# A change to a kernel

A Trainium2 kernel in raw Bass for eight cores. Each change is traced through the code before it is run; then its result is given, and at the end why.

## The inputs

From the reference program:

~~~python
kernel_name = 'mk_prb_d1_jaxref_4096_321ca8'
def setup_inputs(seed: int = 0):
    np.random.seed(seed)
    _w = jnp.asarray
    def _L0_attn_setup():
        import jax, jax.numpy as jnp
        import numpy as np
        H = 4096
        NH = 32
        QR = 1536
        KVR = 512
        RD = 64
        ND = 128
        VD = 128
        QK = RD + ND
        EPS = 1e-06
        THETA = 10000.0
        B, S = (2, 1024)
        def rmsnorm(x, w):
            norm = jnp.sqrt(jnp.sum(x * x, axis=-1, keepdims=True)) * x.shape[-1] ** (-0.5)
            return x / (norm + EPS) * w
        def rope_cos_sin(seq_len):
            inv_freq = 1.0 / THETA ** (jnp.arange(0, RD, 2, dtype=jnp.float32) / RD)
            t = jnp.arange(seq_len, dtype=jnp.float32)
            freqs = jnp.outer(t, inv_freq)
            emb = jnp.concatenate([freqs, freqs], -1)
            return (jnp.cos(emb), jnpp_cos_sin_dummy() if False else jnp.sin(emb))
        def rotate_half(x):
            x1, x2 = jnp.split(x, 2, axis=-1)
            return jnp.concatenate([-x2, x1], axis=-1)
        key = jax.random.key(seed)
        ks = jax.random.split(key, 8)
        sc = 0.02
        return {'hidden_states': jax.random.normal(ks[0], (B, S, H), jnp.float32), 'w_qa': jax.random.normal(ks[1], (H, QR), jnp.float32) * sc, 'g_qa': jnp.ones((QR,), jnp.float32), 'w_qb': jax.random.normal(ks[2], (QR, NH * QK), jnp.float32) * sc, 'w_kva': jax.random.normal(ks[3], (H, KVR + RD), jnp.float32) * sc, 'g_kva': jnp.ones((KVR,), jnp.float32), 'w_kvb': jax.random.normal(ks[4], (KVR, NH * (ND + VD)), jnp.float32) * sc, 'w_o': jax.random.normal(ks[5], (NH * VD, H), jnp.float32) * sc}
    _L0_attn_in = _L0_attn_setup()
    def _L0_ffn_setup():
        import jax, jax.numpy as jnp
        import numpy as np
        OUT, IN, RANK = (4096, 4096, 1024)
        B, T = (4, 4096)
        key = jax.random.key(seed)
        kx, ku, ks, kv = jax.random.split(key, 4)
        x = jax.random.normal(kx, (B, T, IN), dtype=jnp.float32)
        U = jax.random.normal(ku, (OUT, RANK), dtype=jnp.float32) / np.sqrt(OUT)
        S = jax.random.uniform(ks, (RANK,), dtype=jnp.float32, minval=0.1, maxval=10.0)
        S = jnp.sort(S)[::-1]
        V = jax.random.normal(kv, (IN, RANK), dtype=jnp.float32) / np.sqrt(IN)
        return {'x': x, 'U': U, 'S': S, 'V': V}
    _L0_ffn_in = _L0_ffn_setup()
    _d = {
        "L0_attn_hidden_states": _L0_attn_in["hidden_states"],
        "L0_attn_w_qa": _L0_attn_in["w_qa"],
        "L0_attn_g_qa": _L0_attn_in["g_qa"],
        "L0_attn_w_qb": _L0_attn_in["w_qb"],
        "L0_attn_w_kva": _L0_attn_in["w_kva"],
        "L0_attn_g_kva": _L0_attn_in["g_kva"],
        "L0_attn_w_kvb": _L0_attn_in["w_kvb"],
        "L0_attn_w_o": _L0_attn_in["w_o"],
        "L0_ffn_U": _L0_ffn_in["U"],
        "L0_ffn_S": _L0_ffn_in["S"],
        "L0_ffn_V": _L0_ffn_in["V"],
    }
    _x0 = _d["L0_attn_hidden_states"]
    _d["L0_attn_hidden_states"] = jax.random.normal(jax.random.fold_in(jax.random.key(seed), 1), (2, 4096, 4096), dtype=_x0.dtype)
    del _x0
    return _d
~~~

## The kernel

This version passes the check below. Parts that the changes do not touch are left out, as marked.

~~~python
import math
import numpy as np
from contextlib import ExitStack
import concourse.bass as bass
import concourse.mybir as mybir
from concourse.bass_utils import run_bass_kernel_spmd
F32 = mybir.dt.float32
BF16 = mybir.dt.bfloat16
AF = mybir.ActivationFunctionType
ALU = mybir.AluOpType
AX = mybir.AxisListType
D, QR, KVR, NH, RANK = 4096, 1536, 512, 32, 1024
TO, TB = 1024, 4096
RD, ND, VD = 64, 128, 128
DC, QRC, KVC, RC = D // 128, QR // 128, KVR // 128, RANK // 128
TSB, TSO, NQC, KS, NJ = TB // 128, TO // 128, TO // 512, TB // 128, D // 512
KVW, HW, KW = KVR + RD, ND + RD, ND + VD
EPS_LN, EPS_RMS = 1e-5, 1e-6
SCALE = (ND + RD) ** (-0.5)
NW = QRC + RC
NSTR = 3
NSLOT = TSO + NSTR
NP0 = 3
WP, XP = 8, 4
KVH = 290
KVP = 2 * KVH
SC = 16
def build_program():
    nc = bass.Bass("TRN2", target_bir_lowering=False)
    def din(name, shape):
        return nc.dram_tensor(name, list(shape), F32, kind="ExternalInput").ap()
    xb = din("xb", (TSB, 128, DC * 128))
    x = din("x", (TO, D))
    wcols = din("wcols", (NW, 128, DC * 128))
    gs = din("gs", (128, QRC + RC))
    w_qb = din("w_qb", (QR, NH * HW))
    w_kva = din("w_kva", (128, DC * KVW))
    g_kva = din("g_kva", (KVR,))
    w_kvb = din("w_kvb", (KVR, NH * KW))
    w_o = din("w_o", (NJ, 128, NH * 512))
    uT_in = din("uT", (NJ, 128, RC * 512))
    tabs = din("tabs", (128, TSB * 128))
    ident = din("ident", (128, 128))
    perm2 = din("perm2", (128, 128))
# ... lines 45 to 47 left out
    out = nc.dram_tensor("out", [TO, D], F32, kind="ExternalOutput").ap()
    oT_st = nc.dram_tensor("oT_st", [NH, 128, TO], BF16, kind="Internal").ap()
    with ExitStack() as top:
        E = top.enter_context
        def sem(name):
            return E(nc.semaphore(name))
        def at(name, shape, dt, kb):
            return nc.alloc_sbuf_tensor_at(name, shape, dt, offset=16512 + int(kb * 1024))
# ... lines 56 to 68 left out
        NCONST = len(const_vals) + 5
# ... lines 70 to 80 left out
        qsq = [at("qsq0", [128, 512], BF16, 36.53125), at("qsq1", [128, 512], BF16, 37.53125)]
        w_kva_bf = at("w_kva_bf", [128, DC * KVP], BF16, 46.53125)
        u = at("u", [128, KVP], F32, 82.8125)
        kvn_bf = [at(f"kvn_bf{j}", [128, KVR + 128], BF16, 85.125 + 1.25 * j) for j in range(2)]
        stat = at("stat", [128, 32], F32, 87.625)
        ropa = at("ropa", [128, RD], F32, 87.75)
        ropb = at("ropb", [128, RD], F32, 88)
        kd_a = at("kd_a", [128, 128], BF16, 88.25)
        tab = k_cnT[:, (KVC - 1) * TB:KVC * TB]
        X = at("X", [128, NSLOT * DC * 128], BF16, 90.53125)
        sqx = [at(f"sqx{i}", [128, SC * 128], F32, 178.53125 + 8 * i) for i in range(2)]
        wcol = [at(f"wcol{i}", [128, DC * 128], BF16, (178.53125, 186.53125, 154.53125, 162.53125)[i])
                for i in range(4)]
        sqs = [at(f"sqs{i}", [128, 128], F32, 88.5 + 0.5 * i) for i in range(3)]
        mrB = at("mrB", [128, 2 * TO], F32, 194.53125)
        g_kvaB = at("g_kvaB", [128, KVR], F32, 202.53125)
        cwB = at("cwB", [128, KVP], F32, 204.53125)
        knopeT = [at("knopeT0", [128, TB], BF16, 154.53125), at("knopeT1", [128, TB], BF16, 90.53125)]
        V1h = [at("V1h0", [128, TB], BF16, 162.53125), at("V1h1", [128, TB], BF16, 98.53125)]
        PT = [at(f"PT{i}", [128, 1024], BF16, 106.53125 + 2 * i) for i in range(4)]
        qnopeT = [at(f"qnopeT{i}", [128, TO], BF16, 114.53125 + 2 * i) for i in range(2)]
        qropeM = [at(f"qropeM{i}", [128, TO], BF16, 118.53125 + 2 * i) for i in range(2)]
        qr = at("qr", [128, TO], BF16, 122.53125)
# ... lines 104 to 116 left out
        wqr = [at(f"wqr{i}", [128, QRC * 128], BF16, 173.53125 + 8 * i) for i in range(2)]
        wkvb = [at(f"wkvb{i}", [128, KVC * KW], BF16, 176.53125 + 8 * i) for i in range(2)]
        oTs = [at(f"oTs{i}", [128, TO], BF16, 194.53125 + 2 * i) for i in range(2)]
        oTq = at("oTq", [128, 12 * TO], BF16, 46.53125)
        oTk = at("oTk", [128, 16 * TO], BF16, 2.53125)
        oTc = at("oTc", [128, 2 * TO], BF16, 34.53125)
        wo_buf = [at("wo0", [128, NH * 512], BF16, 154.53125), at("wo1", [128, NH * 512], BF16, 90.53125)]
        uT = [at("uT0", [128, RC * 512], BF16, 186.53125), at("uT1", [128, RC * 512], BF16, 122.53125)]
        xres = [at(f"xres{i}", [128, 512], F32, 130.53125 + 2 * i) for i in range(2)]
        stage = [at(f"stage{i}", [128, 512], F32, 134.53125 + 2 * i) for i in range(2)]
        s_ps = [E(nc.psum_tensor(f"sps{i}", [128, 1024], F32)) for i in range(2)]
        av_ps = [E(nc.psum_tensor(f"avps{i}", [128, 512], F32)) for i in range(2)]
        f_both = E(nc.psum_tensor("fps", [128, 1024], F32))
        f_ps = [f_both[:, 0:512], f_both[:, 512:1024]]
        kv_ps, kcn_ps, krp_ps, qu_ps = [s_ps[0], s_ps[1], f_both], av_ps[0], av_ps[1], f_ps
        ssq_ps = s_ps[0]
        out_ps = [s_ps[k // 2][:, (k % 2) * 512:(k % 2) * 512 + 512] for k in range(4)]
        v_const, d_const, d_c32 = sem("v_const"), sem("d_const"), sem("d_c32")
        d_tab = [sem(f"d_tab{i}") for i in range(TSB // 8)]
        d_wk = [sem(f"d_wk{i}") for i in range(WP)]
        d_x0 = [sem(f"d_x0_{i}") for i in range(XP)]
        d_x = [sem(f"d_x{i}") for i in range(NSLOT)]
        t_kv, t_cw, v_cw = sem("t_kv"), sem("t_cw"), sem("v_cw")
        v_ssx, v_nm, v_nv, s_sd, v_r, v_u = (sem(n) for n in ("v_ssx", "v_nm", "v_nv", "s_sd", "v_r", "v_u"))
        s_sx, v_sx, v_sa = sem("s_sx"), sem("v_sx"), sem("v_sa")
        v_ssu, s_t1, v_d, v_rd, v_s, v_kvn = (sem(n) for n in ("v_ssu", "s_t1", "v_d", "v_rd", "v_s", "v_kvn"))
        v_krs, v_ro, v_kro, v_dg = sem("v_krs"), sem("v_ro"), sem("v_kro"), sem("v_dg")
        t_kcn, t_krp, s_kct, s_krp, v_cen = sem("t_kcn"), sem("t_krp"), sem("s_kct"), sem("s_krp"), sem("v_cen")
        v_km, v_kda, t_kr2, v_kr2 = sem("v_km"), sem("v_kda"), sem("t_kr2"), sem("v_kr2")
        d_wcol = [sem(f"d_wcol{i}") for i in range(4)]
        d_cq = sem("d_cq")
        t_q, s_sq, v_raw, t_ssq = sem("t_q"), sem("s_sq"), sem("v_raw"), sem("t_ssq")
        s_rt, v_ra, v_re, v_ri, v_rB = sem("s_rt"), sem("v_ra"), sem("v_re"), sem("v_ri"), sem("v_rB")
        t_h, v_h = sem("t_h"), sem("v_h")
        d_wqn = [sem(f"d_wqn{i}") for i in range(2)]
        d_wqr = [sem(f"d_wqr{i}") for i in range(2)]
        d_wkv = [sem(f"d_wkv{i}") for i in range(2)]
# ... lines 154 to 161 left out
        t_v, s_v = sem("t_v"), sem("s_v")
        t_s, s_exp, t_av, v_add = sem("t_s"), sem("s_exp"), sem("t_av"), sem("v_add")
        v_ls, t_l, s_ln, s_rl, v_o = sem("v_ls"), sem("t_l"), sem("s_ln"), sem("s_rl"), sem("v_o")
        d_os = [sem(f"d_os{i}") for i in range(2)]
# ... lines 166 to 171 left out
        t_out, v_out = sem("t_out"), sem("v_out")
        NST = 32
        def adds_done(g):
            return 15 * (g // 16) + max(g % 16, 1)
        def pairs(t):
            return t // 2 + 1
        QUNITS = [(c, hf) for c in range(QRC) for hf in range(NQC)]
        NQU = len(QUNITS)
        def chunk_done(e, i):
            if i < QRC:
                e.wait_ge(t_q, QUNITS.index((i, 1)) + 1)
            else:
                e.wait_ge(t_h, 2 * (i - QRC) + 2)
        def xslot(it):
            return it if it < TSO else TSO + (it - TSO) % NSTR
        def tile_landed(e, it):
            e.wait_ge(d_x[xslot(it)], 16 if it < TSO else 16 * ((it - TSO) // NSTR + 1))
        def table_landed(e, it):
            e.wait_ge(d_tab[it // 8], 16)
        Xv = X[:].rearrange("p (s c n) -> p s c n", s=NSLOT, c=DC)
        def heads_stored(e, n):
            e.wait_ge(d_os[0], 16 * (n // 2))
            e.wait_ge(d_os[1], 16 * (n // 2))
        def store(e, n):
            j, tc, pb = n // TSO, n % TSO, n % 2
            e.wait_ge(v_out, n + 1)
            e.dma_start(out=out[tc * 128:(tc + 1) * 128, j * 512:(j + 1) * 512], in_=stage[pb][:]
                        ).then_inc(d_out[pb], 16)
        def sync_program(e):
            e.wait_ge(d_wk[WP // 2], 16)
            e.dma_start(out=ident_f32[:], in_=ident[:, :]).then_inc(d_c32, 16)
            e.dma_start(out=g_kvaB[:], in_=g_kva[None, :].broadcast_to((128, KVR))).then_inc(d_c32, 16)
            e.dma_start(out=gsT[:], in_=gs[:, :]).then_inc(d_c32, 16)
            for h in range(-1, NH):
                t = h + 1
                if h >= 1 and h % 2 == 0:
                    e.wait_ge(t_s, h * NST)
                    for r in (0, RD):
                        e.dma_start(out=qropeM[1][r:r + RD, :], in_=qrot[RD:2 * RD, :]).then_inc(d_qrb, 16)
                if h == 0:
                    for r in (0, RD):
                        e.dma_start(out=qropeM[1][r:r + RD, :], in_=qrot[RD:2 * RD, :]).then_inc(d_qrb, 16)
                if 1 <= h < NH - 1:
                    e.wait_ge(v_o, 2 * h)
                    e.dma_start(out=oT_st[h - 1, :, :], in_=oTs[(h - 1) % 2][:]).then_inc(d_os[(h - 1) % 2], 16)
                if t < NH and t % 2 == 0:
                    e.wait_ge(v_rot, pairs(t))
                    if h >= 1:
                        e.wait_ge(t_s, h * NST)
                    for r in (0, RD):
                        e.dma_start(out=qropeM[0][r:r + RD, :], in_=qrot[0:RD, :]).then_inc(d_qra, 16)
                if h == NH - 2:
                    e.wait_ge(t_qn, NH * 2)
# ... lines 225 to 238 left out
            for j in range(NJ):
                for tc in range(TSO):
                    n = j * TSO + tc
                    pb = n % 2
                    if n >= 2:
# ... lines 244 to 246 left out
                    if n >= 1:
                        store(e, n - 1)
            store(e, NJ * TSO - 1)
            for pb in range(2):
                e.wait_ge(d_out[pb], 16 * NJ * TSO // 2)
        def gpsimd_program(e):
            wk_dst = w_kva_bf[:].rearrange("p (c m) -> p c m", c=DC)
            WC, XC = DC // WP, DC // XP
            for k in range(WP):
                if k % (WP // XP) == 0:
                    j = k * XP // WP
                    c = slice(XC * j, XC * j + XC)
                    for it in range(NP0):
                        e.dma_start(out=Xv[:, xslot(it), c, :],
                                    in_=xb[it, :, XC * j * 128:(XC * j + XC) * 128].rearrange("p (c n) -> p c n", c=XC)
                                    ).then_inc(d_x0[j], 16)
                c = slice(WC * k, WC * k + WC)
                e.dma_start(out=wk_dst[:, c, 0:KVW],
                            in_=w_kva[:, WC * k * KVW:(WC * k + WC) * KVW].rearrange("p (c m) -> p c m", c=WC)
                            ).then_inc(d_wk[k], 16)
            def tables(g):
                c = slice(g * 8 * 128, (g + 1) * 8 * 128)
                e.dma_start(out=tab[:, c], in_=tabs[:, c]).then_inc(d_tab[g], 16)
            tables(0)
            for it in range(NP0, TSB):
                s = xslot(it)
                if it >= TSO + NSTR:
                    e.wait_ge(t_kv, it - NSTR + 1)
                e.dma_start(out=Xv[:, s, :, :], in_=xb[it, :, :].rearrange("p (c n) -> p c n", c=DC)
                            ).then_inc(d_x[s], 16)
                if it == NP0:
                    e.dma_start(out=ident_bf[:], in_=ident[:, :]).then_inc(d_const, 16)
                    e.dma_start(out=perm2_bf[:], in_=perm2[:, :]).then_inc(d_const, 16)
                    e.dma_start(out=sel_bf[:], in_=sel[:, :]).then_inc(d_const, 16)
                if it in (6, 8, 10):
                    tables(it // 2 - 2)
            def attention_weights(t):
                wb = t % 2
                e.dma_start(out=wkvb[wb][:].rearrange("p (c m) -> p c m", c=KVC),
                            in_=w_kvb[:, t * KW:(t + 1) * KW].rearrange("(c p) m -> p c m", p=128)
                            ).then_inc(d_wkv[wb], 16)
                e.dma_start(out=wqn[wb][:].rearrange("p (c m) -> p c m", c=QRC),
                            in_=w_qb[:, t * HW:t * HW + ND].rearrange("(c p) m -> p c m", p=128)
                            ).then_inc(d_wqn[wb], 16)
            def rotary_weights(k):
                for v in range(2):
                    e.dma_start(out=wqr[k % 2][:].rearrange("p (c m) -> p c m", c=QRC)[:, :, v * 64:v * 64 + 64],
                                in_=w_qb[:, (2 * k + v) * HW + ND:(2 * k + v) * HW + HW].rearrange("(c p) m -> p c m", p=128)
                                ).then_inc(d_wqr[k % 2], 16)
            for i in range(NW):
                if i < 2:
                    e.wait_ge(v_sx, TSB - 1 + i)
                elif i < 4:
                    e.wait_ge(t_kv, TSB - 4 + i)
                if i >= 4:
                    chunk_done(e, i - 4)
                e.dma_start(out=wcol[i % 4][:], in_=wcols[i, :, :]).then_inc(d_wcol[i % 4], 16)
                if i == 8:
                    e.wait_ge(t_kv, TSB)
                    attention_weights(0)
                    rotary_weights(0)
# ... lines 308 to 323 left out
            e.wait_ge(t_v, NH * 8)
            e.wait_ge(t_av, (NH - 1) * NST)
            for k in range(4):
                c = slice(8 * k * 512, (8 * k + 8) * 512)
                e.dma_start(out=wo_buf[0][:, c], in_=w_o[0, :, c]).then_inc(d_wo0[k], 16)
            for j in range(1, NJ):
                wb = j % 2
                if j == 1:
                    e.wait_ge(t_av, NH * NST)
                    e.wait_ge(v_ls, 2 * NH)
                else:
                    e.wait_ge(t_out, (j - 1) * TSO)
                e.dma_start(out=wo_buf[wb][:], in_=w_o[j, :, :]).then_inc(d_wo[wb], 16)
                e.dma_start(out=uT[wb][:], in_=uT_in[j, :, :]).then_inc(d_u[wb], 16)
        def vector_program(e):
            e.memset(ones_bf[:], 1.0).then_inc(v_const, 1)
            e.memset(ones_f32[:], 1.0).then_inc(v_const, 1)
            e.memset(w_kva_bf[:].rearrange("p (c m) -> p c m", c=DC)[:, :, KVW:KVP], 1.0).then_inc(v_const, 1)
            for i, val in enumerate(const_vals):
                e.memset(const_sb[:, i:i + 1], val).then_inc(v_const, 1)
# ... lines 344 to 346 left out
            def chain(it):
                S = 16 * (it % 2)
                nm, ssx, nv, sd, r = (stat[:, S + k:S + k + 1] for k in range(5))
                ssu, t1, d, rd, s = (stat[:, S + k:S + k + 1] for k in range(5, 10))
                sa = stat[:, S + 11:S + 12]
                q = it * 128
                cos = tab[:, q:q + RD]
                sin = tab[:, q + RD:q + 2 * RD]
                kv = kv_ps[it % 3]
                e.wait_ge(t_kv, it + 1)
                if it >= 1:
                    e.wait_ge(v_krs, it)
                e.scalar_tensor_tensor(junk[:, 0:128], kv[:, KVH:KVH + 128], 1.0 / D, ident_f32[:],
                                       ALU.mult, ALU.mult, accum_out=ssx).then_inc(v_ssx, 1)
                e.tensor_scalar(nm, kv[:, 512 + KVW - KVH:512 + KVW - KVH + 1], -1.0 / D, None, ALU.mult
                                ).then_inc(v_nm, 1)
                e.wait_ge(v_ssx, it + 1)
                e.scalar_tensor_tensor(sa, kv[:, KVH + 128:KVH + 129], 1.0 / D, ssx, ALU.mult, ALU.add
                                       ).then_inc(v_sa, 1)
                e.wait_ge(v_sa, it + 1)
                e.wait_ge(v_nm, it + 1)
                e.scalar_tensor_tensor(nv, nm, nm, sa, ALU.mult, ALU.subtract).then_inc(v_nv, 1)
                e.scalar_tensor_tensor(u[:].rearrange("p (b n) -> p b n", b=2),
                                       cwB[:].rearrange("p (b n) -> p b n", b=2), nm,
                                       kv[:].rearrange("p (b n) -> p b n", b=2)[:, :, 0:KVH],
                                       ALU.mult, ALU.add).then_inc(v_u, 1)
                e.wait_ge(v_u, it + 1)
                e.scalar_tensor_tensor(junk[:], u[:, 0:KVR], 1.0, u[:, 0:KVR], ALU.mult, ALU.mult,
                                       accum_out=ssu).then_inc(v_ssu, 1)
                e.wait_ge(s_sd, it + 1)
                e.reciprocal(r, sd).then_inc(v_r, 1)
                e.wait_ge(v_r, it + 1)
                if it < TSO:
                    if it >= 2:
                        e.wait_ge(t_krp, it - 1)
                    e.tensor_scalar(dgm[it % 2][:], ident_f32[:], nm, None, ALU.mult)
                    e.tensor_scalar(dgr[it % 2][:], ident_f32[:], r, None, ALU.mult).then_inc(v_dg, 1)
                table_landed(e, it)
                e.scalar_tensor_tensor(ropa[:], u[:, KVR:KVW], r, cos, ALU.mult, ALU.mult)
                e.scalar_tensor_tensor(ropb[:, 0:32], u[:, KVR + 32:KVW], r, sin[:, 0:32], ALU.mult, ALU.mult)
                e.scalar_tensor_tensor(ropb[:, 32:64], u[:, KVR:KVR + 32], r, sin[:, 32:64], ALU.mult, ALU.mult
                                       ).then_inc(v_ro, 1)
                e.wait_ge(s_t1, it + 1)
                e.tensor_scalar(d, t1, r, EPS_RMS, ALU.mult, ALU.add).then_inc(v_d, 1)
                e.wait_ge(v_d, it + 1)
                e.reciprocal(rd, d).then_inc(v_rd, 1)
                e.wait_ge(v_ro, it + 1)
                if it >= 2:
                    e.wait_ge(t_krp, it - 1)
                kr = kvn_bf[it % 2][:, KVR + RD * (it % 2):KVW + RD * (it % 2)]
                e.tensor_tensor(kr, ropa[:], ropb[:], ALU.add).then_inc(v_kro, 1)
                e.wait_ge(v_rd, it + 1)
                e.tensor_tensor(s, r, rd, ALU.mult).then_inc(v_s, 1)
                e.wait_ge(v_kro, it + 1)
                e.scalar_tensor_tensor(junk[:, 0:RD], kr, 1.0, kr, ALU.mult, ALU.mult,
                                       accum_out=krss[:, it:it + 1]).then_inc(v_krs, 1)
                e.wait_ge(v_s, it + 1)
                e.scalar_tensor_tensor(kvn_bf[it % 2][:, 0:KVR], u[:, 0:KVR], s, g_kvaB[:], ALU.mult, ALU.mult
                                       ).then_inc(v_kvn, 1)
            def square_sums(it):
                e.wait_ge(s_sx, it + 1)
                if it >= 3:
                    e.wait_ge(t_kv, it - 2)
                e.tensor_reduce(sqs[it % 3][:], sqx[it % 2][:].rearrange("p (n c) -> p n c", c=SC), AX.X, ALU.add
                                ).then_inc(v_sx, 1)
            def centre(k):
                e.wait_ge(s_krp, k + 1)
                e.tensor_tensor(Xv[:, k, :, :], Xv[:, k, :, :],
                                mrB[:, k * 128:(k + 1) * 128][:, None, :].broadcast_to((128, DC, 128)),
                                ALU.add).then_inc(v_cen, 1)
            for it in range(NP0):
                square_sums(it)
            e.wait_ge(d_c32, 48)
            e.wait_ge(t_cw, 1)
            e.tensor_copy(cwB[:, 0:KVH], kcn_ps[:, 0:KVH]).then_inc(v_cw, 1)
            e.tensor_copy(cwB[:, KVH:KVP], krp_ps[:, 0:KVH]).then_inc(v_cw, 1)
            e.wait_ge(v_cw, 2)
            for it in range(TSB):
                chain(it)
                if 1 <= it < TSB - 2:
                    square_sums(it + 2)
                if it >= TSO and it % 2 == 0 and it < 3 * TSO:
                    centre((it - TSO) // 2)
            for n, (qrc, hf) in enumerate(QUNITS):
                e.wait_ge(s_sq, n + 1)
                e.tensor_scalar(q_cnT[:, qrc * TO + hf * 512:qrc * TO + hf * 512 + 512], qu_ps[n % 2][:],
                                g_qaT[:, qrc:qrc + 1], None, ALU.mult).then_inc(v_raw, 1)
                if n == 4:
                    e.wait_ge(v_krs, TSB)
                    e.reduce_max(stat[:, 10:11], krss[:], axis=AX.X).then_inc(v_km, 1)
                    e.wait_ge(v_km, 1)
                    e.wait_ge(d_const, 48)
                    e.tensor_scalar(kd_a[:], ident_bf[:], stat[:, 10:11], None, ALU.mult).then_inc(v_kda, 1)
                if n == 8:
                    e.wait_ge(t_kr2, 1)
                    e.reduce_max(grow[:, 8:9], krp_ps[:, 128:256], axis=AX.X).then_inc(v_kr2, 1)
            e.wait_ge(v_kr2, 1)
            def rms(hf):
                c = slice(hf * 512, hf * 512 + 512)
                dev = mrB[:, TO + hf * 512:TO + hf * 512 + 512]
                e.wait_ge(s_rt, hf + 1)
                e.tensor_tensor(rstdB[:, c], rstdB[:, c], dev, ALU.mult).then_inc(v_ra, 1)
                e.wait_ge(v_ra, hf + 1)
                e.tensor_scalar(rstdB[:, c], rstdB[:, c], EPS_RMS, None, ALU.add).then_inc(v_re, 1)
                e.wait_ge(v_re, hf + 1)
                e.reciprocal(rstdB[:, c], rstdB[:, c]).then_inc(v_ri, 1)
                e.wait_ge(v_ri, hf + 1)
                e.tensor_tensor(rstdB[:, c], rstdB[:, c], dev, ALU.mult).then_inc(v_rB, 1)
            for n in range(RC * NQC):
                rc, hf = n // NQC, n % NQC
                e.wait_ge(t_h, n + 1)
                e.scalar_tensor_tensor(h1sT[:, rc * TO + hf * 512:rc * TO + hf * 512 + 512], qu_ps[n % 2][:],
                                       SvT[:, rc:rc + 1], mrB[:, TO + hf * 512:TO + hf * 512 + 512],
                                       ALU.mult, ALU.mult).then_inc(v_h, 1)
                if 1 <= n <= 2:
                    rms(n - 1)
            e.wait_ge(v_rB, 2)
            def row_sum(g):
                p, a = g % 16, acc[g // 16 % 2]
                e.wait_ge(s_exp, g + 1)
                if p == 1:
                    if g >= 32:
# ... lines 469 to 479 left out
            def head_out(f):
                h, qc = f // 2, f % 2
                e.wait_ge(s_rl, f + 1)
                e.wait_ge(t_av, (f + 1) * 16)
                if qc == 0 and h >= 2:
                    e.wait_ge(d_os[h % 2], 16 * (h // 2))
                e.tensor_tensor(oTs[h % 2][:, qc * 512:qc * 512 + 512], av_ps[qc][:], rl[:], ALU.mult
                                ).then_inc(v_o, 1)
            for h in range(-1, NH):
                t = h + 1
                for i in range(NST):
                    if i == 5 and h >= 1:
                        head_out(2 * h - 1)
                    if i == 21 and h >= 0:
                        head_out(2 * h)
                    if t < NH:
                        if i in ((10, 12), (12, 16))[t % 2]:
                            n = (i - 10) // 2 if t % 2 == 0 else (i - 12) // 4
                            c = slice(n * 512, n * 512 + 512)
                            e.wait_ge(t_qn, t * 2 + n + 1)
                            e.tensor_tensor(qnopeT[t % 2][:, c], f_ps[n][:], rstdB[:, c], ALU.mult
                                            ).then_inc(v_qn, 1)
                        if t % 2 == 0 and (i == 14 or i == 16):
                            n = (i - 14) // 2
                            c = slice(n * 512, n * 512 + 512)
                            e.wait_ge(t_qr, t + n + 1)
                            if n == 0 and t >= 2:
# ... lines 507 to 509 left out
                        if i == 16:
# ... lines 511 to 513 left out
                            if t >= 1:
                                e.wait_ge(t_kb, t)
                            e.tensor_scalar(kdiag[:, 0:128], ident_bf[:], kmax[:, 0:1], None, ALU.mult).then_inc(v_kd, 1)
                        if i == 13 + 6 * (t % 2):
                            e.wait_ge(v_qn, t * 2 + 2)
                            if t >= 1:
                                e.wait_ge(t_qq, t)
                            e.tensor_tensor(qsqn[:], qnopeT[t % 2][:], qnopeT[t % 2][:], ALU.mult).then_inc(v_qsn, 1)
                        if t % 2 == 0:
                            if i == 18:
# ... lines 524 to 532 left out
                            if i == 22 or i == 24:
                                n = (i - 22) // 2
                                c = slice(n * 512, n * 512 + 512)
                                e.wait_ge(t_pm, t + n + 1)
                                e.tensor_tensor(qsin[:, c], av_ps[0][:], sinQ[:, c], ALU.mult).then_inc(v_pm, 1)
# ... lines 538 to 570 left out
        def scalar_program(e):
            e.wait_ge(v_const, NCONST)
            def keys_out(it):
                t = it
                e.wait_ge(t_kcn, it + 1)
                e.activation(k_cnT[:].rearrange("p (c n) -> p c n", c=KVC)[:, :, t * 128:(t + 1) * 128],
                             kcn_ps[:].rearrange("p (c n) -> p c n", c=KVC), AF.Identity).then_inc(s_kct, 1)
                e.wait_ge(t_krp, it + 1)
                r = slice(RD * (it % 2), RD * (it % 2) + RD)
                i = e.activation(ropeP[r, t // 2 * 128:t // 2 * 128 + 128], krp_ps[r, 0:128], AF.Identity)
                if it < TSO:
                    i = e.activation(mrB[:].rearrange("p (b n) -> p b n", b=2)[:, :, t * 128:(t + 1) * 128],
                                     krp_ps[:, 128:384].rearrange("p (b n) -> p b n", b=2), AF.Identity)
                i.then_inc(s_krp, 1)
            def squares(it):
                if it < NP0:
                    for k in range(SC * XP // DC):
                        e.wait_ge(d_x0[k], 16 * NP0)
                else:
                    tile_landed(e, it)
                if it >= 2:
                    e.wait_ge(v_sx, it - 1)
                e.activation(sqx[it % 2][:].rearrange("p (n c) -> p c n", c=SC), Xv[:, xslot(it), 0:SC, :],
                             AF.Square).then_inc(s_sx, 1)
            for it in range(NP0):
                squares(it)
            for it in range(TSB):
                S = 16 * (it % 2)
# ... lines 599 to 609 left out
            for n in range(NQU):
# ... lines 611 to 614 left out
                if n == 0:
                    keys_out(TSB - 1)
            e.wait_ge(t_ssq, NQU)
            for hf in range(NQC):
                c = slice(hf * 512, hf * 512 + 512)
                e.activation(rstdB[:, c], ssq_ps[:, c], AF.Sqrt, scale=1.0 / QR).then_inc(s_rt, 1)
            def log_sums(f):
                e.wait_ge(t_l, f + 1)
                if f >= 1:
                    e.wait_ge(s_rl, f)
                e.activation(lnl[:], f_ps[f % 2 == 0][:], AF.Ln).then_inc(s_ln, 1)
            def recip(f):
                e.wait_ge(s_ln, f + 1)
                if f >= 1:
                    e.wait_ge(v_o, f)
                e.activation(rl[:], lnl[:], AF.Exp, scale=-1.0).then_inc(s_rl, 1)
            for h in range(-1, NH):
                t = h + 1
                for i in range(NST):
                    if i == 0 and 0 <= h:
                        e.wait_ge(t_v, h * 8 + 8)
# ... lines 636 to 644 left out
                    if t < NH:
                        if 1 <= i <= 8:
                            n = i - 1
                            e.wait_ge(t_k, t * 8 + n + 1)
                            if n == 0 and h >= 1:
                                e.wait_ge(t_s, h * NST)
                            e.activation(knopeT[t % 2][:, n * 512:(n + 1) * 512], f_ps[n % 2][:], AF.Identity
                                         ).then_inc(s_k, 1)
                        if i in (8, 10, 12, 14):
                            j = (i - 8) // 2
                            e.wait_ge(s_k, t * 8 + 2 * j + 2)
                            if 4 * t + j >= 2:
                                e.wait_ge(t_ks, (4 * t + j - 1) * 2)
                            e.activation(sq[j % 2][:], knopeT[t % 2][:, j * 1024:(j + 1) * 1024], AF.Square
                                         ).then_inc(s_ksq, 1)
                        if i >= 18 and i % 2 == 0:
                            n = (i - 18) // 2
                            e.wait_ge(t_v, t * 8 + n + 1)
                            if n == 0 and h >= 1:
                                e.wait_ge(t_av, h * NST)
                            e.activation(V1h[t % 2][:, n * 512:(n + 1) * 512], f_ps[n % 2][:], AF.Identity
                                         ).then_inc(s_v, 1)
                    if h >= 0:
                        g = h * NST + i
                        e.wait_ge(t_s, g + 1)
                        if g >= 4:
                            e.wait_ge(t_av, g - 3)
                            e.wait_ge(v_add, adds_done(g - 4))
                        if i == 0:
                            e.wait_ge(v_row, h + 1)
                        e.activation(PT[g % 4][:], s_ps[g % 2][:], AF.Exp, scale=SCALE,
                                     bias=grow[:, h % 2:h % 2 + 1]).then_inc(s_exp, 1)
            log_sums(2 * NH - 1)
            recip(2 * NH - 1)
        def tensor_program(e):
            e.wait_ge(v_const, NCONST)
            def project(it, c):
                kv = kv_ps[it % 3]
                xs = Xv[:, xslot(it), c, :]
                w = c * KVP
                first, last = c == 0, c == DC - 1
                e.matmul(kv[:, 0:KVH], xs, w_kva_bf[:, w:w + KVH], start=first, stop=last, skip_group_check=True)
                i = e.matmul(kv[:, 512:512 + KVH], xs, w_kva_bf[:, w + KVH:w + KVP], start=first, stop=last)
                if c >= SC:
                    i = e.matmul(kv[:, KVH:KVH + 128], xs, xs, start=False, stop=last, skip_group_check=True)
                if last:
                    e.wait_ge(v_sx, it + 1)
                    i = e.matmul(kv[:, KVH + 128:KVH + 129], sqs[it % 3][:], ones_f32[:, 0:1], start=False, stop=True,
                                 skip_group_check=True)
                return i
            def to_keys(it):
                k = kvn_bf[it % 2]
                e.wait_ge(v_kvn, it + 1)
                if it >= 1:
                    e.wait_ge(s_kct, it)
                else:
                    e.wait_ge(d_const, 48)
                for c in range(KVC):
                    i = e.matmul(kcn_ps[:, c * 128:(c + 1) * 128], k[:, c * 128:(c + 1) * 128], ident_bf[:],
                                 start=(c == 0), stop=(c == KVC - 1), skip_group_check=True)
                i.then_inc(t_kcn, 1)
                if it >= 1:
                    e.wait_ge(s_krp, it)
                i = e.matmul(krp_ps[:, 0:128], k[:, KVR:KVR + 128], ident_bf[:], start=True, stop=True,
                             skip_group_check=True)
                if it < TSO:
                    e.wait_ge(v_dg, it + 1)
                    e.matmul(krp_ps[:, 128:256], ones_f32[:], dgm[it % 2][:], start=True, stop=True,
                             skip_group_check=True)
                    i = e.matmul(krp_ps[:, 256:384], ones_f32[:], dgr[it % 2][:], start=True, stop=True,
                                 skip_group_check=True)
                i.then_inc(t_krp, 1)
            for k in range(WP):
                if k % (WP // XP) == 0:
                    e.wait_ge(d_x0[k * XP // WP], 16 * NP0)
                e.wait_ge(d_wk[k], 16)
                chunks = range(k * DC // WP, (k + 1) * DC // WP)
                for c in chunks:
                    w = c * KVP
                    e.matmul(kcn_ps[:, 0:KVH], ones_bf[:], w_kva_bf[:, w:w + KVH],
                             start=(c == 0), stop=(c == DC - 1))
                    i = e.matmul(krp_ps[:, 0:KVH], ones_bf[:], w_kva_bf[:, w + KVH:w + KVP],
                                 start=(c == 0), stop=(c == DC - 1))
                if k == WP - 1:
                    i.then_inc(t_cw, 1)
                for it in range(NP0):
                    for c in chunks:
                        i = project(it, c)
                    if k == WP - 1:
                        i.then_inc(t_kv, 1)
            for it in range(NP0, TSB):
                tile_landed(e, it)
                e.wait_ge(v_u, it - NP0 + 1)
                for c in range(DC):
                    if c == 8 and it == NP0 + 1:
                        to_keys(1)
                    if c == 24:
                        to_keys(0 if it == NP0 else it - 2)
                    i = project(it, c)
                i.then_inc(t_kv, 1)
            def unit(n, w, hf):
                for c in range(DC):
                    i = e.matmul(qu_ps[n % 2][:], w[:, c * 128:(c + 1) * 128], Xv[:, 4 * hf:4 * hf + 4, c, :],
                                 start=(c == 0), stop=(c == DC - 1), skip_group_check=True)
                return i
            def squares(n):
                qrc, hf = QUNITS[n]
                e.wait_ge(s_sq, n + 1)
                e.matmul(ssq_ps[:, hf * 512:hf * 512 + 512], ones_bf[:], qsq[n % 2][:], start=(qrc == 0),
                         stop=(qrc == QRC - 1), skip_group_check=True).then_inc(t_ssq, 1)
            for n, (qrc, hf) in enumerate(QUNITS):
                e.wait_ge(d_wcol[qrc % 4], 16 * (qrc // 4 + 1))
                if n >= 2:
                    e.wait_ge(v_raw, n - 1)
                if n == 0:
                    e.wait_ge(v_u, TSB - 2)
                    e.wait_ge(v_cen, TSO)
                unit(n, wcol[qrc % 4], hf).then_inc(t_q, 1)
                if n == 0:
                    to_keys(TSB - 2)
                    e.wait_ge(v_u, TSB - 1)
                elif n == 1:
                    to_keys(TSB - 1)
                if n >= 1:
                    squares(n - 1)
                if n == 6:
                    e.wait_ge(v_kda, 1)
                    e.wait_ge(s_krp, TSB)
                    e.matmul(krp_ps[:, 128:256], ones_bf[:], kd_a[:], start=True, stop=True,
                             skip_group_check=True).then_inc(t_kr2, 1)
            for n in range(RC * NQC):
                rc, hf = n // NQC, n % NQC
                i = QRC + rc
                e.wait_ge(d_wcol[i % 4], 16 * (i // 4 + 1))
                if n < 2:
                    e.wait_ge(v_raw, NQU - 1 + n)
                else:
                    e.wait_ge(v_h, n - 1)
                unit(NQU + n, wcol[i % 4], hf).then_inc(t_h, 1)
                if n == 0:
                    squares(NQU - 1)
            e.wait_ge(v_u, TSB)
            e.wait_ge(s_kct, TSB)
            e.wait_ge(v_kr2, 1)
            e.wait_ge(s_rt, NQC)
            def scores(g):
                h, qc = g // NST, g // 16 % 2
                q = slice(qc * 512, qc * 512 + 512)
                if g % NST == 0:
                    e.wait_ge(s_k, h * 8 + 8)
                    e.wait_ge(v_qn, h * 2 + 2)
                for gg in (g, g + 1):
                    if gg >= 2:
                        e.wait_ge(s_exp, gg - 1)
                    for v in range(2):
                        k = (2 * (gg % 16) + v) * 128
                        e.matmul(s_ps[gg % 2][:, v * 512:v * 512 + 512], knopeT[h % 2][:, k:k + 128],
                                 qnopeT[h % 2][:, q], start=True, stop=False)
                if g % NST == 0:
                    if h % 2 == 0:
                        e.wait_ge(d_qra, 32 * (h // 2 + 1))
                    else:
                        e.wait_ge(d_qrb, 32 * (h // 2 + 1))
                for gg in (g, g + 1):
                    p = gg % 16
                    for v in range(2):
                        r = slice(RD * v, RD * v + RD)
                        i = e.matmul(s_ps[gg % 2][:, v * 512:v * 512 + 512], ropeP[r, p * 128:p * 128 + 128],
                                     qropeM[h % 2][r, q], start=False, stop=True)
                    i.then_inc(t_s, 1)
            def av(g):
                h, qc, p = g // NST, g // 16 % 2, g % 16
                e.wait_ge(s_exp, g + 1)
                if qc == 0 and p % 2 == 0:
                    e.wait_ge(s_v, h * 8 + p // 2 + 1)
                if p == 0 and g >= NST:
                    e.wait_ge(v_o, g // 16 - 1)
                if p == 0 and qc == 0:
                    e.wait_ge(v_row, h + 1)
                if p == 0 and qc == 1 and h + 1 < NH:
                    e.wait_ge(v_kx, h + 2)
                for u in range(2):
                    k = (2 * p + u) * 128
                    i = e.matmul(av_ps[qc][:], V1h[h % 2][:, k:k + 128], PT[g % 4][:, u * 512:u * 512 + 512],
                                 start=(p == 0 and u == 0), stop=(p == 15 and u == 1), skip_group_check=True)
                i.then_inc(t_av, 1)
            def sum_rows(f):
                e.wait_ge(v_ls, f + 1)
                e.matmul(f_ps[f % 2 == 0][:], ones_bf[:], lsum[:], start=True, stop=True).then_inc(t_l, 1)
            for h in range(-1, NH):
                t = h + 1
                w = t % 2
                for i in range(NST):
                    if h >= 0 and i % 2 == 0:
                        scores(h * NST + i)
                    if t < NH:
                        if i < 8:
# ... lines 842 to 886 left out
                        else:
# ... lines 888 to 897 left out
                            for slot in (2 * half, 2 * half + 1):
                                ts = n * 4 + slot
                                for c in range(KVC):
                                    m = e.matmul(f_ps[n % 2][:, slot * 128:(slot + 1) * 128],
                                                 k_cnT[:, c * TB + ts * 128:c * TB + ts * 128 + 128],
                                                 wkvb[w][:, c * KW + ND:c * KW + KW],
                                                 start=(slot == 0 and c == 0), stop=(slot == 3 and c == KVC - 1),
                                                 skip_group_check=True)
                            if half == 1:
                                m.then_inc(t_v, 1)
                        for n in ((i - 9, i - 8) if i in (9, 11, 13, 15) else ()):
# ... lines 909 to 911 left out
                            for k in range(4):
                                col = n * 4 + k
                                m = e.matmul(av_ps[1][:, col:col + 1],
                                             sq[n // 2 % 2][:, (n % 2) * 512 + k * 128:(n % 2) * 512 + k * 128 + 128],
                                             ones_bf[:, 0:1], start=True, stop=True, skip_group_check=True)
                            m.then_inc(t_ks, 1)
                        if t % 2 == 0 and (i == 21 or i == 23):
# ... lines 919 to 924 left out
                            e.matmul(av_ps[0][:], perm2_bf[:], qr[:, n * 512:n * 512 + 512], start=True, stop=True,
                                     skip_group_check=True).then_inc(t_pm, 1)
                        if i == 25:
                            e.wait_ge(v_qsn, t + 1)
# ... lines 929 to 940 left out
                        if i == 28:
                            e.wait_ge(v_kd, t + 1)
                            e.wait_ge(v_qd, t + 1)
                            e.matmul(av_ps[0][:, 0:256], ones_bf[:], kdiag[:], start=True, stop=True,
                                     skip_group_check=True).then_inc(t_kb, 1)
                    if h * NST + i >= 2 and h >= 0:
                        av(h * NST + i - 2)
# ... lines 948 to 957 left out
            def head_tokens(c, tc):
                src, k = (oTq, c) if c < 12 else (oTk, c - 12) if c < 28 else (oTc, c - 28) if c < 30 else (oTs[c - 30], 0)
                return src[:, k * TO + tc * 128:k * TO + tc * 128 + 128]
# ... lines 961 to 976 left out
            def ffn_part(n):
                j, tc = n // TSO, n % TSO
                if tc == 0:
                    e.wait_ge(d_u[j % 2], 16 * (j // 2 + 1))
                for rc in range(RC):
                    i = e.matmul(out_ps[n % 4], h1sT[:, rc * TO + tc * 128:rc * TO + tc * 128 + 128],
                                 uT[j % 2][:, rc * 512:(rc + 1) * 512], start=False, stop=(rc == RC - 1))
                return i
            e.wait_ge(s_exp, NH * NST - 1)
            heads_part(0, 0, 16)
            av(NH * NST - 1)
# ... lines 988 to 990 left out
            for n in range(1, NJ * TSO):
                j = n // TSO
                if n == 2:
                    e.wait_ge(s_exp, NH * NST)
                if n >= 4:
                    e.wait_ge(v_out, n - 3)
# ... lines 997 to 1007 left out
def make_tables():
    t = np.arange(TB, dtype=np.float64)
    inv = 1.0 / (10000.0 ** (np.arange(0, RD, 2, dtype=np.float64) / RD))
    freqs = np.outer(t, inv)
    emb = np.concatenate([freqs, freqs], axis=-1)
    return np.cos(emb).astype(np.float32), np.sin(emb).astype(np.float32)
def make_consts():
    ident = np.eye(128, dtype=np.float32)
    perm2 = np.zeros((128, 128), dtype=np.float32)
    for o in (0, 64):
        for i in range(32):
            perm2[o + i + 32, o + i] = -1.0
            perm2[o + i, o + i + 32] = 1.0
    sel = np.zeros((128, 256), dtype=np.float32)
    sel[0:64, 0:128] = 1.0
    sel[64:128, 128:256] = 1.0
    return ident, perm2, sel
def make_in_map(weights, x_full, r):
# ... lines 1026 to 1033 left out
    m.update(xb=np.ascontiguousarray(xo).reshape(TSB, 128, DC * 128),
             x=np.ascontiguousarray(x_full[own]),
             tabs=np.ascontiguousarray(tab.reshape(TSB, 128, 128).transpose(1, 0, 2)).reshape(128, TSB * 128),
             cosq=np.tile(cos[own].T, (2, 1)), sinq=np.tile(sin[own].T, (2, 1)),
             ident=ident, perm2=perm2, sel=sel)
    return m
def by_partition(w):
    return np.ascontiguousarray(w.reshape(-1, 128, w.shape[1]).transpose(1, 0, 2)).reshape(128, -1)
def column_blocks(w):
    return np.stack([by_partition(w[:, j * 512:(j + 1) * 512]) for j in range(NJ)])
# ... lines 1044 to 1062 left out
    for core in range(8):
# ... lines 1064 to 1067 left out
    for core in range(8):
# ... lines 1069 to 1072 left out
~~~

## The check

Each version is built for the chip and then run in the instruction-level simulator with its race detector on. The run must end, and the outputs must be finite and agree with the reference within bounds. A version can fail by a data race, a semaphore race, a deadlock, NaN or inf, wrong values, a read of memory that it has not written, or a refusal by the build. The simulator fills memory that was never written with NaN and refuses most reads of bytes that still belong to an earlier tile.

## Change 1, to the kernel above

~~~diff
--- before.py
+++ after.py
@@ -790,25 +790,23 @@
             def scores(g):
                 h, qc = g // NST, g // 16 % 2
                 q = slice(qc * 512, qc * 512 + 512)
+                lo, hi = slice(0, RD), slice(RD, 2 * RD)
                 if g % NST == 0:
                     e.wait_ge(s_k, h * 8 + 8)
                     e.wait_ge(v_qn, h * 2 + 2)
-                for gg in (g, g + 1):
-                    if gg >= 2:
-                        e.wait_ge(s_exp, gg - 1)
-                    for v in range(2):
-                        k = (2 * (gg % 16) + v) * 128
-                        e.matmul(s_ps[gg % 2][:, v * 512:v * 512 + 512], knopeT[h % 2][:, k:k + 128],
-                                 qnopeT[h % 2][:, q], start=True, stop=False)
-                if g % NST == 0:
                     if h % 2 == 0:
                         e.wait_ge(d_qra, 32 * (h // 2 + 1))
                     else:
                         e.wait_ge(d_qrb, 32 * (h // 2 + 1))
                 for gg in (g, g + 1):
                     p = gg % 16
-                    for v in range(2):
-                        r = slice(RD * v, RD * v + RD)
+                    if gg >= 2:
+                        e.wait_ge(s_exp, gg - 1)
+                    for v, r, first in ((0, lo, True), (1, hi, True), (1, lo, False), (0, hi, False)):
+                        k = (2 * p + v) * 128
+                        e.matmul(s_ps[gg % 2][:, v * 512:v * 512 + 512], knopeT[h % 2][r, k:k + 128],
+                                 qnopeT[h % 2][r, q], start=first, stop=False)
+                    for v, r in ((0, lo), (1, hi)):
                         i = e.matmul(s_ps[gg % 2][:, v * 512:v * 512 + 512], ropeP[r, p * 128:p * 128 + 128],
                                      qropeM[h % 2][r, q], start=False, stop=True)
                     i.then_inc(t_s, 1)
~~~

### Trace

1. The diff has one site, `scores(g)`.
   - Hunk line 1 adds `lo = 0:64` and `hi = 64:128`.
   - The `d_qra`/`d_qrb` wait moves ahead of the no-rope products.
   - The products on `knopeT`/`qnopeT` change from two K=128 matmuls per gg to four K=64 matmuls, in the order (v0,lo), (v1,hi), (v1,lo), (v0,hi).
   - The rope products of gg now follow those of the same gg, before gg+1 starts. `t_s` still rises once per gg.
   - Banks touched are the two halves of `s_ps[gg % 2]`. Each half is 512 fp32, so exactly one 2 KiB bank.

2. Is the arithmetic still complete? For gg=0 the bank of v=0 gets (lo, start=True), (hi, start=False) and rope `ropeP[0:64]` (stop=True). The bank of v=1 gets (hi, start=True), (lo, start=False) and rope `ropeP[64:128]`. Rows 0:64 plus rows 64:128 give the full contraction over 128. `k = (2 * p + v) * 128` with `p = gg % 16` is the old key offset: gg=0 gives 0 and 128, gg=17 gives 256 and 384, gg=31 gives 3840 and 3968. Taken in issue order, the values are the old sums up to rounding.

3. Are the accumulate flags sound? Each bank sees exactly one start=True, and it is that bank's first matmul. It clears the bits of its own bank only, and the M=128 output covers all four quadrants. The v=1 clear cannot touch v=0's bank, since columns 512:1024 are the next 2 KiB. The later start=False matmuls find set bits and add. `stop` has no effect on the bits. Nothing is lost here.

4. Are the operands legal? Both operands of each half start at partition 0 or at partition 64, the same for `knopeT` and `qnopeT`. These are permitted row starts, and `ropeP[r]` with `qropeM[r]` already uses them. K=64, M=128, N=512, with bf16 inputs and fp32 output, fits one bank. No new buffer is allocated, so no space sum is needed.

5. Can the moved rope wait deadlock?
   - Even head 2: `d_qra` must reach 64. The sync program issues those copies at h=1 (t=2), after `v_rot >= 2` and `t_s >= 32`. Head 0's 32 score increments come earlier on the PE. The producers of `v_rot` are partly left out, but the old code also waited for `d_qra` before any `t_s` increment of head 2. Only four no-rope matmuls and their `s_exp` waits lay between, and they carry no increment.
   - Odd head 1: `d_qrb >= 32` comes from sync h=0, with no wait before the copies. Odd head 3 comes from sync h=2, after `t_s >= 64`, which counts heads 0 and 1.
   - Last head 31: sync h=30 waits for `t_s >= 960`, the scores of heads 0 to 29.
   
   None of these needs an increment that lies behind the moved wait.

6. Can the `s_exp` waits now block?
   - g=0: gg=0 and gg=1 have no wait.
   - g=2: gg=2 waits for `s_exp >= 1` and gg=3 waits for `s_exp >= 2`. Exp 1 needs `t_s >= 2`, which was met at g=0.
   - g=16: gg=17 waits for `s_exp >= 16`, that is exp 15. It needs `t_s >= 16`, `t_av >= 12` and the adds of 11. The PE has issued `av` through 13 by then, giving `t_av` 14.
   - g=1022: gg=1023 waits for exp 1021, whose scores were issued at g=1020.
   
   `t_s` for gg now arrives before gg+1 starts, which only lets exp run earlier. No cycle appears.

7. Is the exp read of `s_ps` ordered with the PE writes? The `t_s` increment sits on the last rope matmul, (v1,hi). Matmuls complete in program order, so it covers the five before it. The next write to the same `s_ps` is two gg later and waits for `s_exp >= gg - 1`, the exp that read it. That cross-engine order holds. gg+1 writes the other `s_ps` tensor, whose two banks are different.

8. Are the PE writes within one bank ordered against each other? Call the banks b0 (v=0) and b1 (v=1). The new issue sequence for one gg is:
   - lo→b0
   - hi→b1
   - lo→b1
   - hi→b0
   - rope lo→b0
   - rope hi→b1

   Rows 0:64 and rows 64:128 are disjoint row tiles of the array. The Trainium skill on the tensor engine states that such tiles run concurrently, starting about 4 ns apart. Its PSUM page states that different row tiles cannot access one bank at the same time, that the ISA does not prevent it, and that software must synchronise them. Two such writes into one bank × quadrant raise a collision or leave wrong sums.

9. With those facts, the second and third matmuls are `(1, hi, True)` then `(1, lo, False)`. They use different row tiles, the same bank b1 and all four quadrants. lo→b1 shares rows only with lo→b0, which started before hi→b1. It may therefore begin as that one finishes streaming, while hi→b1, begun slightly later, is still writing. No semaphore wait sits between them, since the loop contains only `e.matmul`. The fourth and fifth, hi→b0 and rope lo→b0, form the same kind of pair.

10. Does in-order start and completion close it? Starting and ending in order still allows overlap, and overlap is the purpose of row tiling. The order protects a semaphore on the last matmul. It does not keep two streams off one bank. The alternating v order keeps the intended partners, lo→b0 with hi→b1 and lo→b1 with hi→b0, on different banks. It leaves the boundary between those pairs open.

11. Did the former version have this pair? Its K=128 products occupied all rows, so each shared rows with any neighbour. Its rope products ran lo→b0, hi→b1, then lo and hi into the other tensor's two banks. No two disjoint row tiles met in one bank there. The hazard is therefore new, and it recurs at every gg from 0 to 1023.

12. Other places: PE neighbours such as `av` use K=128 and other banks. The left-out parts of the PE loop carry no changed line. `s_k >= h*8+8` and `v_qn >= h*2+2` still precede the first reads of `knopeT` and `qnopeT`.

13. Weighing: the sums, flags, operands, cross-engine waits and progress all close. The open fault is the unordered writes of two row tiles into one PSUM bank, first met at gg=0 of head 0 between hi→b1 and lo→b1. Forecast: a race report on PSUM. The remaining doubt is whether the detector treats two same-queue matmuls as ordered despite their row tiles. If it does, the version would pass.

Verdict before the run: it fails with a data race (chance of passing: 33 in 100).

### Result

The version failed with a data race.

~~~text
PsumBankConflict: PSUM bank conflict (core 0): PE WRITE(sps0) and the earlier PE WRITE(sps0) both use PSUM bank 1, partitions 0-31, and nothing orders them: the earlier instruction is PE instruction #4398 and engine PE is only synchronized with PE instructions through #4363. PSUM collision: two Tensor Engine matmuls from different row tiles (stationary operands at SBUF partitions 64 and 0, tiling mode 64x128) write the same PSUM bank quadrant (partitions 0-127 and 0-127) without ordering. The PE array runs different row tiles of one tiling mode concurrently; on trn2 this is NRT error 1004 (PSUM_COLLISION) at 4 or more fp32 columns per matmul and silently wrong sums at 1-2 columns.
Prior Instruction I-17952 :  PE Matmult out=[dt.float32@sps0_set+512:[[1024, 128], [1, 512]]] in=[dt.bfloat16@qnopeT0_96_set+65536:[[1024, 64], [1, 512]], dt.bfloat16@knopeT0_88_set+262272:[[4096, 64], [1, 128]]] start_tensor_calc=True stop_tensor_calc=False tile_size=(64, 128) tile_position=(64, 0) 
Current Instruction I-17953 :  PE Matmult out=[dt.float32@sps0_set+512:[[1024, 128], [1, 512]]] in=[dt.bfloat16@qnopeT0_96_set:[[1024, 64], [1, 512]], dt.bfloat16@knopeT0_88_set+128:[[4096, 64], [1, 128]]] start_tensor_calc=False stop_tensor_calc=False tile_size=(64, 128) tile_position=(0, 0) 
~~~

## Trying a fix

Steps 8 and 9 found it: I-17952 is `(1, hi, True)` at tile_position (64, 0), I-17953 is `(1, lo, False)` at (0, 0), both in bank 1 of sps0, unordered beyond #4363. Each bank's change of row tile, rope products included, needs one completion wait.

~~~diff
--- before.py
+++ after.py
@@ -161,4 +161,5 @@
         v_kk, v_qx, v_qd = sem("v_kk"), sem("v_qx"), sem("v_qd")
         t_v, s_v = sem("t_v"), sem("s_v")
+        t_rowt = sem("t_rowt")
         t_s, s_exp, t_av, v_add = sem("t_s"), sem("s_exp"), sem("t_av"), sem("v_add")
         v_ls, t_l, s_ln, s_rl, v_o = sem("v_ls"), sem("t_l"), sem("s_ln"), sem("s_rl"), sem("v_o")
@@ -803,11 +804,18 @@
                     if gg >= 2:
                         e.wait_ge(s_exp, gg - 1)
-                    for v, r, first in ((0, lo, True), (1, hi, True), (1, lo, False), (0, hi, False)):
+                    for v, r in ((0, lo), (1, hi)):
                         k = (2 * p + v) * 128
                         e.matmul(s_ps[gg % 2][:, v * 512:v * 512 + 512], knopeT[h % 2][r, k:k + 128],
-                                 qnopeT[h % 2][r, q], start=first, stop=False)
+                                 qnopeT[h % 2][r, q], start=True, stop=False)
                     for v, r in ((0, lo), (1, hi)):
                         i = e.matmul(s_ps[gg % 2][:, v * 512:v * 512 + 512], ropeP[r, p * 128:p * 128 + 128],
-                                     qropeM[h % 2][r, q], start=False, stop=True)
+                                     qropeM[h % 2][r, q], start=False, stop=False)
+                i.then_inc(t_rowt, 1)
+                e.wait_ge(t_rowt, g // 2 + 1)
+                for gg in (g, g + 1):
+                    for v, r in ((1, lo), (0, hi)):
+                        k = (2 * (gg % 16) + v) * 128
+                        i = e.matmul(s_ps[gg % 2][:, v * 512:v * 512 + 512], knopeT[h % 2][r, k:k + 128],
+                                     qnopeT[h % 2][r, q], start=False, stop=True)
                     i.then_inc(t_s, 1)
             def av(g):
~~~

Before the wait, rows 0:64 write only the v=0 banks and rows 64:128 only the v=1 banks; after it they swap. `t_rowt` gains one per call, 512 in all, from a matmul already issued, so it cannot block. Reuse of a bank still waits for `s_exp`. Each bank keeps one start and four products. The remaining risks are the total of semaphores, partly left out, and unprinted K=64 neighbours; both look small. Chance of passing: 88 in 100.

The patched version passed the check.

The run confirms that the reported conflict is gone and that the check found no other; the patched version was not run on a chip. The patch cures the fault and keeps the split. It gives up overlap across the one wait per call, and `t_s` for gg again rises after the products of gg+1 have begun. "Each bank keeps one start and four products" is false: each bank gets three products. The forecast's view of the semaphore total and unprinted K=64 neighbours rests on left-out lines.

## Why change 1 failed

The Trainium skill's page on PSUM decides the case: matmuls from different row tiles may not access one bank at the same time, and software must order them, since place in the PE queue does not. Before the change, products over all 128 rows stood in front of the rope products, whose neighbouring halves went to different banks. A chip would be exposed too: 512 fp32 columns per matmul is past the page's measured threshold of four for error 1004.

The trace in hindsight. Steps 8 and 9 decided it, and they hold. Step 13's doubt, whether the detector takes same-queue matmuls as ordered despite their row tiles, is settled: it does not. The second pair in step 9, hi→b0 with rope lo→b0, was not reported, since the run stopped earlier; the patched version orders it with the same wait, so no run tested it alone. Step 5 rested partly on unseen `v_rot` producers. The patched version keeps the rope wait ahead of the products and its run ended, which bears step 5 out for all heads.

To carry over. When a K=128 matmul is split into row halves that accumulate in one PSUM bank, check every two matmuls that no completion wait separates, adjacent or not, for different row tiles on the same bank and quadrant, including the seam between otherwise bank-alternating pairs and the products that follow.
